# A change to a kernel

A Trainium2 kernel in raw Bass. Each change is traced through the code before it is run; then its result is given, and at the end why.

## The inputs

From the reference program:

~~~python
kernel_name = 'mk_adj_preln_d2_adj_r2_764b65'
~~~

The reference program's inputs, by name, type and shape:

~~~text
x: float32 [16, 512, 256]
adj: float32 [16, 512, 512]
L0_gnn_W1: float32 [512, 256]
L0_gnn_b1: float32 [512]
L0_gnn_gamma: float32 [512]
L0_gnn_beta: float32 [512]
L0_gnn_W2: float32 [256, 512]
L0_gnn_b2: float32 [256]
L1_gnn_Wv: float32 [256, 256]
L1_gnn_bv: float32 [256]
L1_gnn_aw: float32 [512, 1]
L1_gnn_ab: float32 [1]
L1_gnn_Wk: float32 [3, 256, 256]
L1_gnn_bk: float32 [3, 256]
~~~

## The kernel

This version passes the check below. Parts that the changes do not touch are left out, as marked.

~~~python
from contextlib import ExitStack
import math
import concourse.bass as bass
from concourse import mybir
P = 128
F32 = mybir.dt.float32
F32R = mybir.dt.float32r
I32 = mybir.dt.int32
ALU = mybir.AluOpType
ACT = mybir.ActivationFunctionType
FIRST_WAIT = 13
EPS_LN = 1e-5
EPS_ROW = 1e-12
SLOPE = 0.2
MID = (1.0 + SLOPE) / 2
ARM = (1.0 - SLOPE) / 2
class Step:
    def __init__(self, k4, par, k=None, batches=None):
        self.k4 = k4
        self.par = par
        self.k = k
        have = (lambda d: True) if k is None else (lambda d: 0 <= k + d < batches)
        self.here, self.prev, self.prev2, self.next, self.next2 = (have(d) for d in (0, -1, -2, 1, 2))
def at(s, ahead, tile=3):
    return s.k4 + (4 * ahead + tile + 1)
# ... lines 26 to 29 left out
def wait(eng, sem, value):
    if not isinstance(value, int) or value > 0:
        eng.wait_ge(sem, value)
def run_steps(eng, batches, body, setup=None):
    last = batches - 2
# ... lines 35 to 45 left out
def build(nc, x, adj, adj_t, w1_t, b1, gamma, beta, w2_t, b2, wv_t, bv, aw, ab, wk, bk, out):
    NB, C, D = x.shape
    HID = w1_t.shape[1]
    TI = C // P
    TD = D // P
# ... lines 51 to 54 left out
    with ExitStack() as ctx:
        def sb(name, shape, dt):
            return ctx.enter_context(nc.sbuf_tensor(name, [P] + shape, dt))
        def sem(name):
            return ctx.enter_context(nc.semaphore(name))
        ps0 = ctx.enter_context(nc.psum_tensor("ps0", [P, 4, 512], F32))
        ps1 = ctx.enter_context(nc.psum_tensor("ps1", [P, 4, 512], F32))
# ... lines 62 to 64 left out
        inc = sb("inc", [2, TI, C], F32R)
# ... lines 66 to 71 left out
        part_a = sb("part_a", [4, 512], F32R)
# ... lines 73 to 82 left out
        p_lo = sb("p_lo", [TI, D], F32R)
# ... lines 84 to 86 left out
        e_sb = sb("e_sb", [TI, C], F32)
        hw = sb("hw", [C], F32)
        a_hi = sb("a_hi", [TI, C], F32R)
        a_lo = sb("a_lo", [TI, C], F32R)
# ... lines 91 to 109 left out
        sj = sb("sj", [TI], F32)
# ... lines 111 to 113 left out
        si = sb("si", [TI], F32)
# ... lines 115 to 120 left out
        ident = sb("ident", [P], F32)
# ... lines 122 to 154 left out
        pe_m, pe_u, pe_z, pe_nt, pe_y, pe_g, pe_o = (
            sem(n) for n in ("pe_m", "pe_u", "pe_z", "pe_nt", "pe_y", "pe_g", "pe_o"))
        pe_xt, pe_y2, pe_si, pe_y10, pe_p, pe_v = (
# ... lines 158 to 160 left out
        ac_xl, ac_v, ac_xt, ac_y2, ac_abs, ac_er, ac_exp, ac_a, ac_y10, ac_p = (
            sem(n) for n in ("ac_xl", "ac_v", "ac_xt", "ac_y2", "ac_abs", "ac_er", "ac_exp", "ac_a", "ac_y10", "ac_p"))
        po_xb, h_hi_made, h_lo_made, po_skip, po_out, po_y0, po_plo, po_glo = (
            sem(n) for n in ("po_xb", "h_hi_made", "h_lo_made", "po_skip", "po_out", "po_y0",
                             "po_plo", "po_glo"))
        dv_inc, dv_inct, dv_hw, dv_a, dv_alo = (sem(n) for n in ("dv_inc", "dv_inct", "dv_hw", "dv_a", "dv_alo"))
        dv_bec, dv_be, dv_mlo, dv_ulo, dv_dn, dv_z, dv_ntlo, dv_ylo, dv_g, dv_x1 = (
# ... lines 168 to 172 left out
        dv_ahi, dv_vx = sem("dv_ahi"), sem("dv_vx")
        dv_dnt = [sem(f"dv_dnt{i}") for i in range(4)]
        dv_xtlo, dv_y2lo, dv_si, dv_sj, dv_ric, dv_ri, dv_p, dv_v, dv_glo, dv_out = (
            sem(n) for n in ("dv_xtlo", "dv_y2lo", "dv_si", "dv_sj", "dv_ric", "dv_ri", "dv_p", "dv_v",
                             "dv_glo",
                             "dv_out"))
        def f32(ap):
            return ap.bitcast(F32)
# ... lines 181 to 185 left out
        def glo(s, ahead, tile=3):
# ... lines 187 to 195 left out
        def _(sp):
# ... lines 197 to 199 left out
            def load_w_row(s, ahead):
                row = adj_first[bass.ds(s.k4 + 4 * ahead, 1)].broadcast_to([P, C])
                sp.dma_start(w_row[:, :], row).then_inc(ld_wr, 16)
# ... lines 203 to 211 left out
            sp.dma_start(w1_f, w1_t.rearrange("(c p) n -> p c n", p=P)).then_inc(ld_w1, 16)
            sp.dma_start(b2_row[:, :], rows(b2, D)).then_inc(ld_b2, 16)
            sp.dma_start(w2_f, w2_t.rearrange("(c p) n -> p c n", p=P)).then_inc(ld_w2, 16)
# ... lines 215 to 233 left out
            def step(s):
# ... lines 235 to 256 left out
                if s.next and s.k != 0:
                    wait(sp, dv_inc, at(s, 1, 1))
                    load_adj(s, 1, 1)
                    wait(sp, dv_a, at(s, -1))
# ... lines 261 to 267 left out
            sp.wait_ge(st_out, 16 * (NB - 1 + TI))
        @block.gpsimd
        def _(pool):
# ... lines 271 to 276 left out
            pool.memset(ident[:, :], 0.0).then_inc(su_pool, 1)
            pool.wait_ge(su_pool, 2)
            pool.affine_select(out=ident[:, :], in_=ident[:, :], compare_op=ALU.not_equal, fill=1.0, base=0,
                               pattern=[[-1, P]], channel_multiplier=1).then_inc(su_pool, 1)
            pool.memset(f32(y2_hi[:, :, D:D2]), 1.0).then_inc(su_pool, 1)
            def rs_of_pair(s, lo_t):
                hi_t = lo_t + 2
                wait(pool, dv_mvx, at(s, 1, hi_t - 1))
                pool.tensor_scalar(v_x[:, lo_t:hi_t], mv_x[:, lo_t:hi_t, 1], EPS_LN, 1.0, ALU.add,
                                   ALU.mult).then_inc(po_vx, 2)
# ... lines 287 to 289 left out
            def rs_of_x(s):
                lo_t, hi_t = (0 if s.next else TI), (2 * TI if s.prev else TI)
                wait(pool, dv_mvx, at(s, 1))
                pool.tensor_scalar(v_x[:, lo_t:hi_t], mv_x[:, lo_t:hi_t, 1], EPS_LN, 1.0, ALU.add,
                                   ALU.mult).then_inc(po_vx, 4)
# ... lines 295 to 297 left out
            def h_hi_of(s, t):
                pool.tensor_scalar(h_hi[:, t, 0:D], h_f[:, t, :], 1.0, 0.0, ALU.mult,
                                   ALU.add).then_inc(h_hi_made, 1)
            def h_lo_of(s, t):
                wait(pool, h_hi_made, at(s, 1, t))
                pool.tensor_tensor(h_lo[:, t, :], h_f[:, t, :], f32(h_hi[:, t, 0:D]),
                                   ALU.subtract).then_inc(h_lo_made, 1)
            def skip_of(s, t):
                o = 1 - s.par
                wait(pool, ac_hf, at(s, 1, t))
# ... lines 308 to 315 stand in the diff
                if s.next:
                    wait(pool, pe_m, at(s, 0))
                    for t in range(TI):
                        skip_of(s, t)
                        h_hi_of(s, t)
                        h_lo_of(s, t)
            def step(s):
# ... lines 323 to 332 left out
                if s.next and s.k != -1:
                    wait(pool, ld_x, dma_at(s, 0))
                    wait(pool, dv_x1, at(s, -1))
                    for c in range(TI):
                        pool.tensor_tensor(skip[:, o, c, :], xin[:, c, :], b2_row[:, :], ALU.add).then_inc(po_xb, 1)
                if s.k not in (-1, 0):
                    h_parts(s)
                if s.prev2 and s.prev:
                    for t in range(TI - 1):
                        wait(pool, ac_v, at(s, -2, t))
                        pool.tensor_tensor(x1[:, q, t, :], y10[:, t, D:], x1[:, q, t, :], ALU.add).then_inc(po_out, 1)
                if s.here:
                    wait(pool, dv_mvr, at(s, 0))
                    pool.tensor_scalar(v_r[:, :], mv_r[:, :, 1], EPS_LN, 1.0, ALU.add, ALU.mult).then_inc(po_vr, 4)
                    wait(pool, po_vr, at(s, 0))
                    pool.tensor_tensor(rs_r[:, :], v_r[:, :], minus_half[:, 0:TI], ALU.pow).then_inc(po_rsr, 4)
                if s.prev2 and s.prev:
                    for t in range(TI - 1, TI):
                        wait(pool, ac_v, at(s, -2, t))
                        pool.tensor_tensor(x1[:, q, t, :], y10[:, t, D:], x1[:, q, t, :], ALU.add).then_inc(po_out, 1)
# ... lines 353 to 359 left out
                if s.prev and s.here:
                    wait(pool, dv_alo, at(s, -1))
                    y0_of(s)
                if s.here and s.next:
                    for t in range(TI):
                        wait(pool, ac_g, at(s, 0, t))
                        pool.tensor_tensor(g_lo[:, t, :], g_f[:, t, :], f32(g_hi[:, t, :]),
                                           ALU.subtract).then_inc(po_glo, 1)
                if s.k == 0:
                    pool.wait_ge(dv_inct, 2 * TI)
                    for t in range(TI):
                        skip_of(s, t)
                    pool.wait_ge(su_wkhi, 1)
                    wait(pool, dv_x1, at(s, 0))
# ... lines 374 to 386 stand in the diff
                        pool.wait_ge(dv_vx, h + 1)
                        pool.tensor_tensor(rs_x[:, pair], v_x[:, pair], minus_half[:, pair],
                                           ALU.pow).then_inc(po_rsx, 2)
            def setup():
                pool.wait_ge(dv_inct, TI)
                pool.wait_ge(ld_b2, 16)
                for c in range(TI):
                    pool.wait_ge(ld_x0[c // 2], 16)
                    pool.tensor_tensor(skip[:, 0, c, :], xin[:, c, :], b2_row[:, :], ALU.add).then_inc(po_xb, 1)
                for c in range(TI):
                    pool.wait_ge(po_xb, c + 1)
                    pool.wait_ge(ac_hf, c + 1)
                    pool.tensor_tensor(skip[:, 0, c, :], skip[:, 0, c, :], h_f[:, c, :],
                                       ALU.add).then_inc(po_skip, 1)
# ... lines 401 to 404 left out
                pool.tensor_tensor(bk_row[:, :], bk_f[:, 0, :], bk_f[:, 1, :], ALU.add).then_inc(su_rows, 1)
                pool.wait_ge(su_rows, 2)
                pool.tensor_tensor(bk_row[:, :], bk_row[:, :], bk_f[:, 2, :], ALU.add).then_inc(su_rows, 1)
# ... lines 408 to 410 left out
        def _(act):
# ... lines 412 to 426 left out
            def step(s):
                q, o = s.par, 1 - s.par
                if s.here:
                    for d in range(TD):
                        wait(act, pe_u, at(s, 0, 2 * d + 1))
                        act.activation(part_a[:, d, :], ps0[:, d, :], ACT.Copy).then_inc(ac_u, 2)
# ... lines 433 to 446 left out
                def xt_of(t):
                    if s.prev:
                        wait(act, pe_xt, at(s, -1, 2 * t + 1))
                        act.activation(xt_hi[:, t * 512:(t + 1) * 512], ps0[:, t, :], ACT.Copy).then_inc(ac_xt, 2)
# ... lines 451 to 460 left out
                def relu_v(t):
                    if s.prev2 and s.prev:
                        wait(act, dv_v, at(s, -2, t))
                        act.activation(y10[:, t, D:], y10[:, t, D:], ACT.Relu).then_inc(ac_v, 1)
                def y2_of(t):
                    if s.prev:
                        wait(act, pe_y2, at(s, -1, t))
                        act.activation(y2_hi[:, t, 0:D], ps0[:, (t + 2) % 4, 0:D], ACT.Copy).then_inc(ac_y2, 1)
# ... lines 469 to 480 left out
                else:
                    act.wait_ge(su_w2, 1)
                    act.activation(w2_hi[:, :, :], w2_c[:, :, :], ACT.Copy).then_inc(su_w2hi, 1)
# ... lines 484 to 487 left out
                if s.k == 0:
                    act.wait_ge(su_pe, 1)
                    act.activation(c_e[:, :], ps1[:, 2, 0:1], ACT.Identity, bias=ab_c[:, :]).then_inc(su_c, 1)
                    act.activation(c0_row[:, :], ps1[:, 0, 0:D], ACT.Copy).then_inc(su_c, 1)
                    act.activation(wk_f[:, :, D:D2], ps1[:, 1, 0:2 * TD].rearrange("p (a b) -> p a b", a=TD),
                                   ACT.Copy).then_inc(su_wk, 1)
                    act.wait_ge(su_c, 1)
                    act.activation(c_e[:, :], ps1[:, 2, 1:2], ACT.Identity, bias=c_e[:, :]).then_inc(su_c, 1)
# ... lines 496 to 505 left out
                def spread(t):
                    if s.prev:
                        if t == 0:
                            wait(act, pe_si, at(s, -1))
# ... lines 510 to 516 stand in the diff
                        bank = (t + 2) % 4
                        act.activation(e_sb[:, t, :], e_sb[:, t, :], ACT.Exp, bias=sj_mid[:, bank:bank + 1],
                                       scale=ARM).then_inc(ac_exp, 1)
                def eps_of_rows():
                    if s.prev:
                        for h in range(2):
                            act.activation(er[:, 2 * h:2 * h + 2], si[:, 2 - 2 * h:4 - 2 * h], ACT.Exp,
                                           bias=ln_eps[:, :], scale=-MID).then_inc(ac_er, 2)
                def y10_out(t):
                    if s.prev:
                        wait(act, po_out, at(s, -2, t))
                        if t == 0:
                            wait(act, po_plo, at(s, -2))
                        wait(act, pe_y10, at(s, -1, t))
                        act.activation(y10[:, t, :], ps1[:, (t + 1) % 4, :], ACT.Copy).then_inc(ac_y10, 1)
                def nt_hi(t):
                    if s.here:
                        wait(act, pe_nt, at(s, 0, t))
                        act.activation(part_a[:, t, :], ps0[:, t, :], ACT.Copy).then_inc(ac_nt, 1)
                def hi_of_a(t):
                    if s.prev:
                        wait(act, dv_a, at(s, -1, t))
                        act.activation(a_hi[:, t, :], e_sb[:, t, :], ACT.Copy).then_inc(ac_a, 1)
                if s.prev and not s.here:
                    spread(0)
                    spread(1)
                    exp(0)
                    spread(2)
# ... lines 545 to 554 stand in the diff
                    for t in range(TI):
                        wait(act, dv_p, at(s, -1, t))
                        act.activation(p_hi[:, t, :], y10[:, t, 0:D], ACT.Copy).then_inc(ac_p, 1)
                    return
                def y_hi(t):
                    if s.here:
# ... lines 561 to 563 left out
                        act.activation(part_a[:, t, 0:D], ps1[:, (t + 1) % 4, 0:D], ACT.Copy,
# ... lines 565 to 571 left out
                def p_hi_of():
                    if s.prev:
                        for t in range(TI):
                            wait(act, dv_p, at(s, -1, t))
                            act.activation(p_hi[:, t, :], y10[:, t, 0:D], ACT.Copy).then_inc(ac_p, 1)
                def g_hi_of():
                    if s.here:
                        for t in range(TI):
                            wait(act, dv_g, at(s, 0, t))
                            act.activation(g_hi[:, t, :], g_f[:, t, :], ACT.Copy).then_inc(ac_g, 1)
# ... lines 582 to 598 left out
                if s.k == 0:
# ... lines 600 to 607 left out
                    act.activation(wk_hi[:, :, :], wk_f, ACT.Copy).then_inc(su_wkhi, 1)
                    return
                y_hi(0)
                hi_of_a(1)
                y_hi(1)
                hi_of_a(2)
# ... lines 614 to 616 left out
                hi_of_a(3)
                if s.k == -1:
                    m_hi()
                    act.wait_ge(ld_w1, 16)
                    for d in range(TD):
                        act.activation(w1_hi[:, d, :], w1_f[:, d, :], ACT.Copy).then_inc(su_w1hi, 1)
                elif s.next:
                    m_hi()
# ... lines 625 to 632 stand in the diff
            def mm(dst, stationary, moving, first, last):
                return pe.matmul(dst, stationary, moving, start=first, stop=last, skip_group_check=True)
            def col(t):
                return slice(t * P, (t + 1) * P)
            pe.wait_ge(su_pool, 3)
            for _ in range(FIRST_WAIT):
                mm(ps1[:, 3, 0:P], ident[:, :], ident[:, :], True, True)
            pe.wait_ge(su_ones, 3)
            def mean_of_beta():
                pe.wait_ge(su_gb, 2)
                for c in range(TH):
                    mm(ps1[:, 0, 0:D], beta_f[:, c, :], w2_f[:, c, :], c == 0, c == TH - 1)
# ... lines 645 to 659 left out
            def step(s):
                q, o = s.par, 1 - s.par
                if s.here:
                    if s.k != 0:
                        wait(pe, dv_inct, at(s, 0))
                    for d in range(TD):
                        if s.prev2:
                            wait(pe, dv_p, at(s, -2, d))
                        for e in range(TI):
# ... lines 669 to 672 left out
                            mm(ps0[:, d, :], part_b[:, e, d * P:(d + 1) * P], inct[:, q, e, :], e == 0, False)
                            last = mm(ps0[:, d, :], part_b[:, e, D + d * P:D + (d + 1) * P], inct[:, q, e, :],
                                      False, e == TI - 1)
                        last.then_inc(pe_u, 2)
                def v_tile(s, t, ps):
                    if s.prev2:
                        for j in range(TI):
                            if t == 0:
                                wait(pe, po_plo, at(s, -2, j))
                            mm(ps[:, t, 0:D], a_hi[:, j, col(t)], p_hi[:, j, :], j == 0, False)
                            mm(ps[:, t, 0:D], a_hi[:, j, col(t)], p_lo[:, j, :], False, False)
# ... lines 684 to 693 stand in the diff
                    return mm(ps0[:, t, 0:D2], a_lo[:, j, col(t)], y2_hi[:, j, :], False, j == TI - 1)
                if s.prev2 and s.here:
                    wait(pe, dv_x1, at(s, -1))
# ... lines 697 to 719 stand in the diff
                            mean_of_gamma()
                        for d in range(TD):
                            if t == 0:
                                wait(pe, dv_ulo, at(s, 0, 2 * d + 1))
                            if t == 0 and d == 0 and s.prev2:
                                wait(pe, dv_p, at(s, -2))
                            if s.k == 0 and t == 0:
                                pe.wait_ge(su_w1lo, d + 1)
                            u_hi, u_lo = part_a[:, d, col(t)], part_a[:, TD + d, col(t)]
                            mm(ps0[:, t, :], u_hi, w1_hi[:, d, :], d == 0, False)
                            mm(ps0[:, t, :], u_hi, w1_lo[:, d, :], False, False)
                            last = mm(ps0[:, t, :], u_lo, w1_hi[:, d, :], False, d == TD - 1)
# ... lines 732 to 735 left out
                if s.prev:
                    if s.here:
                        wait(pe, ac_xl, at(s, -1))
                    for t in range(2):
                        if s.here:
                            wait(pe, dv_z, at(s, 0, t))
                        else:
                            wait(pe, dv_v, at(s, -2, t))
                            wait(pe, ac_xl, at(s, -1, 2 * t + 1))
                        for j in range(2):
                            for d in range(TD):
                                last = pe.transpose(ps0[:, t, col(2 * j + d)], xl[:, 2 * t + j, col(d)],
                                                    ident[:, :])
                        last.then_inc(pe_xt, 2)
# ... lines 750 to 755 stand in the diff
                    for t in range(TI):
                        bank = (t + 2) % 4
                        if s.here and t < 2:
                            wait(pe, dv_z, at(s, 0, bank))
                        wait(pe, dv_xtlo, at(s, -1, t | 1))
                        for d in range(TD):
                            xt = slice((2 * t + d) * P, (2 * t + d + 1) * P)
                            mm(ps0[:, bank, 0:D2], xt_hi[:, xt], wk_hi[:, d, 0:D2], d == 0, False)
# ... lines 764 to 790 stand in the diff
                        wait(pe, dv_y2lo, at(s, -1))
                        wait(pe, dv_sj, at(s, -1))
                    for t in range(TI):
                        wait(pe, ac_relu, at(s, 0, t))
                        for c in range(TH):
                            last = pe.transpose(ps0[:, t, col(c)], r_sb[:, t, col(c)], ident[:, :])
                        last.then_inc(pe_nt, 1)
                y10_tile(2)
                y10_tile(3)
                if s.here:
# ... lines 801 to 803 left out
                    for t in range(TI):
                        wait(pe, dv_ntlo, at(s, 0, t))
                        if s.prev:
                            wait(pe, ac_y10, at(s, -1, t))
                        bank = (t + 1) % 4
# ... lines 809 to 824 left out
                def m_stage():
                    wait(pe, dv_inc, at(s, 1))
                    wait(pe, h_lo_made, at(s, 1))
                    for t in range(TI):
                        for i in range(TI):
                            mm(ps0[:, t, 0:D2], inc[:, o, i, col(t)], h_hi[:, i, :], i == 0, False)
                            last = mm(ps0[:, t, 0:D], inc[:, o, i, col(t)], h_lo[:, i, :], False, i == TI - 1)
                        last.then_inc(pe_m, 1)
                def g_stage():
                    for t in range(TI):
                        for i in range(TI):
                            if t == 0:
                                wait(pe, dv_ylo, at(s, 0, i))
                            mm(ps1[:, (t + 1) % 4, 0:D], inc[:, q, i, col(t)], part_a[:, i, 0:D], i == 0, False)
# ... lines 839 to 844 stand in the diff
                        if s.next:
                            wait(pe, dv_mlo, at(s, 1, t))
                        else:
                            wait(pe, dv_ntlo, at(s, 0, t))
                        for j in range(TI):
                            if t == 0:
                                wait(pe, ac_a, at(s, -1, j))
                            mm(ps0[:, t, 0:D2], a_hi[:, j, col(t)], y2_hi[:, j, :], j == 0, False)
                            mm(ps0[:, t, 0:D], a_hi[:, j, col(t)], y2_lo[:, j, :], False, False)
                        for j in range(TI):
                            if t == 0:
                                wait(pe, dv_alo, at(s, -1, j))
                            last = mm(ps0[:, t, 0:D2], a_lo[:, j, col(t)], y2_hi[:, j, :], False, j == TI - 1)
                        last.then_inc(pe_p, 1)
# ... lines 859 to 869 stand in the diff
                                wait(pe, ac_a, at(s, -1, j))
                                wait(pe, dv_alo, at(s, -1, j))
                            last = p_part(t, j)
                        last.then_inc(pe_p, 1)
                if s.k == -1:
                    m_first()
                elif s.k == 0:
                    g_stage()
                    m_stage()
                elif s.next:
                    m_stage()
# ... lines 881 to 891 stand in the diff
                    for t in range(TI):
                        for e in range(TI):
                            if t == 0:
                                wait(pe, *glo(s, 0, e))
                            mm(ps1[:, (t + 1) % 4, 0:D], inct[:, q, e, col(t)], g_hi[:, e, :], e == 0, False)
                            last = mm(ps1[:, (t + 1) % 4, 0:D], inct[:, q, e, col(t)], g_lo[:, e, :], False,
                                      e == TI - 1)
                        last.then_inc(pe_o, 1)
            run_steps(pe, NB, step)
        @block.vector
        def _(dve):
            def step(s):
                q, o = s.par, 1 - s.par
                def stats_x(t, ahead):
                    if s.next2 if ahead == 2 else s.next:
                        if s.k == -1:
                            dve.wait_ge(ld_x0[t // 2], 16)
                        elif t == 0:
                            wait(dve, ld_x, dma_at(s, ahead - 1))
                        dve.bn_stats(st_x[:, t, :], xin[:, t, :]).then_inc(dv_stx, 1)
                def sums(t, s=s):
                    if s.next:
# ... lines 914 to 917 left out
                        dve.scalar_tensor_tensor(hw[:, :], f32(inc[:, 1 - s.par, t, :]), 1.0, w_row[:, :], ALU.mult,
                                                 ALU.mult, accum_out=dn_t[:, 0, t:t + 1]).then_inc(dv_hw, 1)
                def adj_of(t):
                    return adj_late[:, t % 2, :] if s.k == -1 and t >= 2 else adj_sb[:, t % 2, :]
                def incidence(t):
                    if s.next:
                        if s.k == -1:
                            dve.wait_ge(ld_a0[t], 16)
                        elif t % 2 == 0:
                            wait(dve, ld_a, half_at(s, 0, t // 2))
                        if t == 0:
                            wait(dve, pe_g, at(s, -1))
                        dve.tensor_scalar(inc[:, o, t], adj_of(t), 0.0, None,
                                          ALU.not_equal).then_inc(dv_inc, 1)
                def u_lo(d, s=s):
                    if s.here:
                        wait(dve, ac_u, at(s, 0, 2 * d + 1))
                        dve.tensor_tensor(part_a[:, TD + d, :], ps0[:, d, :], f32(part_a[:, d, :]),
                                          ALU.subtract).then_inc(dv_ulo, 2)
                def v_tile(t):
                    if s.prev2 and (s.here or not s.prev or t > 1):
# ... lines 939 to 945 stand in the diff
                                                 ALU.mult, ALU.add).then_inc(dv_v, 1)
                        if not s.prev:
                            dve.wait_ge(dv_v, at(s, -2, t))
                            dve.scalar_tensor_tensor(x1[:, q, t, :], y10[:, t, D:], 0.0, x1[:, q, t, :],
                                                     ALU.max, ALU.add).then_inc(dv_out, 1)
                def lo_of_xt(t):
                    if s.prev:
                        wait(dve, ac_xt, at(s, -1, 2 * t + 1))
                        dve.tensor_tensor(xt_lo[:, t * 512:(t + 1) * 512], ps0[:, t, :],
                                          f32(xt_hi[:, t * 512:(t + 1) * 512]), ALU.subtract).then_inc(dv_xtlo, 2)
# ... lines 956 to 961 left out
                def shift_of_x(lo_t, hi_t):
                    wait(dve, po_rsx, at(s, 1, hi_t - 1))
                    dve.scalar_tensor_tensor(nb_x[:, lo_t:hi_t], mv_x[:, lo_t:hi_t, 0], -1.0, rs_x[:, lo_t:hi_t],
                                             ALU.mult, ALU.mult).then_inc(dv_nbx, hi_t - lo_t)
                def norm_x():
# ... lines 967 to 978 left out
                    dve.scalar_tensor_tensor(nb_x[:, lo_t:hi_t], mv_x[:, lo_t:hi_t, 0], -1.0, rs_x[:, lo_t:hi_t],
                                             ALU.mult, ALU.mult).then_inc(dv_nbx, 4)
# ... lines 981 to 993 left out
                def safe_total():
                    dve.wait_ge(dv_dnt[0], at(s, 0))
                    dve.scalar_tensor_tensor(safe, total, 0.0, neg, ALU.max, ALU.add).then_inc(dv_dnt[1], 4)
# ... lines 997 to 999 left out
                def dn_of_total():
                    dve.wait_ge(dv_dnt[2], at(s, 0))
                    dve.tensor_tensor(dn[:, :], inv, pos, ALU.mult).then_inc(dv_dn, 4)
                def z_tile(t):
                    if s.here:
# ... lines 1005 to 1008 left out
                        dve.scalar_tensor_tensor(r_sb[:, t, :], ps0[:, t, :], dn[:, t:t + 1], b1_row[:, :],
                                                 ALU.mult, ALU.add).then_inc(dv_z, 1)
# ... lines 1011 to 1014 left out
                def lo_of_y2(t):
                    if s.prev:
                        wait(dve, ac_y2, at(s, -1, t))
                        dve.tensor_tensor(y2_lo[:, t, :], ps0[:, (t + 2) % 4, 0:D], f32(y2_hi[:, t, 0:D]),
                                          ALU.subtract).then_inc(dv_y2lo, 1)
                def lo_of_nt(t):
                    if s.here:
                        wait(dve, ac_nt, at(s, 0, t))
                        dve.tensor_tensor(part_b[:, t, :], ps0[:, t, :], f32(part_a[:, t, :]),
                                          ALU.subtract).then_inc(dv_ntlo, 1)
                def mult_a(t):
                    if s.prev:
                        wait(dve, ac_exp, at(s, -1, t))
                        dve.tensor_tensor(e_sb[:, t, :], e_sb[:, t, :], adjt_sb[:, o, t, :],
                                          ALU.mult).then_inc(dv_a, 1)
                def lo_of_a(t):
                    if s.prev:
                        wait(dve, ac_a, at(s, -1, t))
                        dve.tensor_tensor(a_lo[:, t, :], e_sb[:, t, :], f32(a_hi[:, t, :]),
                                          ALU.subtract).then_inc(dv_alo, 1)
                def y_lo(t):
                    if s.here:
# ... lines 1037 to 1039 left out
                        dve.scalar_tensor_tensor(part_a[:, t, D:], ps1[:, (t + 1) % 4, 0:D], rs_r[:, t:t + 1],
                                                 f32(part_a[:, t, 0:D]), ALU.mult,
                                                 ALU.subtract).then_inc(dv_ylo, 1)
# ... lines 1043 to 1049 left out
                def m_lo(t):
                    if s.next:
                        wait(dve, ac_m, at(s, 1, t))
                        dve.scalar_tensor_tensor(part_b[:, t, D:], ps0[:, t, 0:D], be[:, o, t:t + 1],
                                                 f32(part_b[:, t, 0:D]), ALU.mult, ALU.subtract).then_inc(dv_mlo, 1)
# ... lines 1055 to 1063 left out
                def row_sums(tiles, made):
                    dve.wait_ge(ac_er, at(s, -1))
                    dve.tensor_tensor(ri_t[:, tiles], ps0[:, tiles, D], er[:, tiles], ALU.add).then_inc(dv_ric, made)
                def p_tile(t):
                    dve.scalar_tensor_tensor(y10[:, t, 0:D], ps0[:, t, 0:D], ri[:, o, t:t + 1], y10[:, t, 0:D],
                                             ALU.mult, ALU.add).then_inc(dv_p, 1)
                def p_out():
                    wait(dve, pe_p, at(s, -1))
                    row_sums(slice(0, TI), 4)
                    dve.wait_ge(dv_ric, at(s, -1))
                    dve.reciprocal(ri[:, o, :], ri_t[:, :]).then_inc(dv_ri, 4)
                    wait(dve, ac_y10, at(s, -1))
                    dve.wait_ge(dv_ri, at(s, -1))
                    for t in range(TI):
                        p_tile(t)
                def g_out():
                    wait(dve, pe_xt, at(s, -1))
                    for t in range(TI):
                        wait(dve, pe_g, at(s, 0, t))
                        dve.scalar_tensor_tensor(g_f[:, t, :], ps1[:, (t + 1) % 4, 0:D], be[:, q, t:t + 1],
                                                 c0_row[:, :], ALU.mult, ALU.add).then_inc(dv_g, 1)
# ... lines 1085 to 1097 left out
                def x1_tile(t):
# ... lines 1099 to 1102 left out
                    dve.scalar_tensor_tensor(x1[:, q, t, :], ps1[:, (t + 1) % 4, 0:D], dn[:, t:t + 1],
                                             skip[:, q, t, :], ALU.mult, ALU.add).then_inc(dv_x1, 1)
                def stats_x1(t):
                    dve.wait_ge(dv_x1, at(s, 0, t))
# ... lines 1107 to 1117 left out
                def first_loads():
                    def h_lo_of(t):
                        wait(dve, ac_hf, at(s, 1, t))
                        wait(dve, h_hi_made, at(s, 1, t))
                        dve.tensor_tensor(h_lo[:, t, :], h_f[:, t, :], f32(h_hi[:, t, 0:D]),
                                          ALU.subtract).then_inc(h_lo_made, 1)
# ... lines 1124 to 1158 left out
                def w1_lo_of(d):
                    dve.wait_ge(su_w1hi, d + 1)
                    dve.tensor_tensor(w1_lo[:, d, :], w1_f[:, d, :], f32(w1_hi[:, d, :]),
                                      ALU.subtract).then_inc(su_w1lo, 1)
                def first_step():
# ... lines 1164 to 1179 left out
                    for c in range(TH):
                        last = dve.scalar_tensor_tensor(w2_c[:, c, :], w2_f[:, c, :], gam_c[:, c:c + 1],
# ... lines 1182 to 1188 left out
                    dve.tensor_tensor(w2_lo[:, :, :], w2_c[:, :, :], f32(w2_hi[:, :, :]), ALU.subtract).then_inc(su_w2lo, 1)
# ... lines 1190 to 1233 left out
                if s.next or s.here:
                    chain = norm_x()
                elif s.prev:
                    for h in range(2):
                        pair = slice(TI + 2 * h, TI + 2 * h + 2)
# ... lines 1239 to 1246 stand in the diff
                    next(chain, None)
                    incidence(1)
                    next(chain, None)
                    if s.here:
                        sign_of_total()
# ... lines 1252 to 1291 left out
                z_tile(3)
                stats_r(2)
                lo_of_xt(0)
                stats_r(3)
                if s.here:
# ... lines 1297 to 1321 stand in the diff
                if s.here:
                    sums(1)
                    mult_a(0)
                    lo_of_nt(0)
                    mult_a(1)
                    lo_of_nt(1)
                    lo_of_nt(2)
                    mult_a(2)
# ... lines 1330 to 1332 left out
                    lo_of_a(0)
                    mult_a(3)
                    y_lo(0)
                    lo_of_a(1)
                    y_lo(1)
                    lo_of_a(2)
                    y_lo(2)
                    y_lo(3)
                    lo_of_a(3)
                elif s.prev:
                    last_scores()
                sums(2)
                stats_x(0, 2)
                sums(3)
                m_parts()
# ... lines 1348 to 1354 stand in the diff
                        wait(dve, ac_y10, at(s, -1, t))
                        wait(dve, pe_p, at(s, -1, t))
                        row_sums(slice(t, t + 1), 1)
                        dve.wait_ge(dv_ric, at(s, -1, t))
                        dve.reciprocal(ri[:, o, t:t + 1], ri_t[:, t:t + 1]).then_inc(dv_ri, 1)
# ... lines 1360 to 1364 left out
                    stats_x(t, 2)
                if s.next:
                    p_out()
                if s.here and not s.next:
                    for t in range(TI):
# ... lines 1370 to 1377 stand in the diff
def kernel(x, adj, L0_gnn_W1, L0_gnn_b1, L0_gnn_gamma, L0_gnn_beta, L0_gnn_W2, L0_gnn_b2,
           L1_gnn_Wv, L1_gnn_bv, L1_gnn_aw, L1_gnn_ab, L1_gnn_Wk, L1_gnn_bk):
    import numpy as np
    import concourse.bacc as bacc
    from concourse.bass_utils import run_bass_kernel_spmd
    def columns(v):
        return np.asarray(v).reshape(-1, P).T
    adj = np.asarray(adj)
    data = {
# ... lines 1387 to 1390 left out
        "aw": np.asarray(L1_gnn_aw).reshape(2, -1, P).transpose(2, 1, 0), "ab": L1_gnn_ab,
# ... lines 1392 to 1403 left out
~~~

## The check

Each version is built for the chip and then run in the instruction-level simulator with its race detector on. The run must end, and the outputs must be finite and agree with the reference within bounds. A version can fail by a data race, a semaphore race, a deadlock, NaN or inf, wrong values, a read of memory that it has not written, or a refusal by the build. The simulator fills memory that was never written with NaN and refuses most reads of bytes that still belong to an earlier tile.

## Change 1, to the kernel above

~~~diff
--- before.py
+++ after.py
@@ -308,8 +308,8 @@
                 wait(pool, po_xb, at(s, 1, t))
                 pool.tensor_tensor(skip[:, o, t, :], skip[:, o, t, :], h_f[:, t, :],
                                    ALU.add).then_inc(po_skip, 1)
-            def y0_of(s):
-                for t in range(TI):
+            def y0_of(s, tiles=range(TI)):
+                for t in tiles:
                     wait(pool, ac_y10, at(s, -1, t))
                     pool.tensor_tensor(y10[:, t, D:], y10[:, t, D:], bk_row[:, :], ALU.add).then_inc(po_y0, 1)
             def h_parts(s):
@@ -374,13 +374,15 @@
                     for d in range(TD):
                         pool.tensor_tensor(wk_lo[:, d, :], wk_f[:, d, :], f32(wk_hi[:, d, :]),
                                            ALU.subtract).then_inc(su_wklo, 1)
+                if s.prev and not s.here:
+                    y0_of(s, range(2))
                 if s.prev:
                     for t in range(TI):
                         wait(pool, ac_p, at(s, -1, t))
                         pool.tensor_tensor(p_lo[:, t, :], y10[:, t, 0:D], f32(p_hi[:, t, :]),
                                            ALU.subtract).then_inc(po_plo, 1)
                 if s.prev and not s.here:
-                    y0_of(s)
+                    y0_of(s, range(2, TI))
                 if s.here and not s.next:
                     for h in range(2):
                         pair = slice(TI + 2 * h, TI + 2 * h + 2)
@@ -510,7 +512,8 @@
                             wait(act, dv_sj, at(s, -1))
                             wait(act, dv_alo, at(s, -2))
                         bank = (t + 2) % 4
-                        act.activation(e_sb[:, t, :], ps1[:, 0, :], ACT.Abs, bias=sj[:, bank:bank + 1]).then_inc(ac_abs, 1)
+                        row = ps1[:, 0, :] if s.here else ps0[:, 3, :]
+                        act.activation(e_sb[:, t, :], row, ACT.Abs, bias=sj[:, bank:bank + 1]).then_inc(ac_abs, 1)
                 def exp(t):
                     if s.prev:
                         wait(act, ac_abs, at(s, -1, t))
@@ -545,10 +548,11 @@
                     spread(3)
                     exp(1)
                     exp(2)
+                    wait(act, dv_a, at(s, -1, 1))
+                    act.activation(a_hi[:, 1, :], e_sb[:, 1, :], ACT.Copy).then_inc(ac_a, 2)
                     exp(3)
-                    for t in (2, 3):
-                        wait(act, dv_a, at(s, -1, t))
-                        act.activation(a_hi[:, t, :], e_sb[:, t, :], ACT.Copy).then_inc(ac_a, 3 if t == 2 else 1)
+                    hi_of_a(2)
+                    hi_of_a(3)
                     eps_of_rows()
                     for t in range(TI):
                         y10_out(t)
@@ -625,8 +629,8 @@
                     g_hi_of()
                     p_hi_of()
                 else:
+                    g_hi_of()
                     p_hi_of()
-                    g_hi_of()
             run_steps(act, NB, step)
         @block.tensor
         def _(pe):
@@ -684,10 +688,25 @@
                         for j in range(TI):
                             last = mm(ps[:, t, 0:D], a_lo[:, j, col(t)], p_hi[:, j, :], False, j == TI - 1)
                         last.then_inc(pe_v, 1)
-                def v_part(t, j):
+                def v_of_p_hi(t, j):
                     mm(ps1[:, t, 0:D], a_hi[:, j, col(t)], p_hi[:, j, :], j == 0, False)
                     mm(ps1[:, t, 0:D], a_lo[:, j, col(t)], p_hi[:, j, :], False, False)
-                    return mm(ps1[:, t, 0:D], a_hi[:, j, col(t)], p_lo[:, j, :], False, j == TI - 1)
+                def v_last():
+                    wait(pe, ac_y10, at(s, -2))
+                    for j in range(2):
+                        wait(pe, ac_p, at(s, -2, j))
+                        for t in range(TI):
+                            v_of_p_hi(t, j)
+                    for t in range(TI):
+                        for j in range(2, TI):
+                            if t == 0:
+                                wait(pe, ac_p, at(s, -2, j))
+                            v_of_p_hi(t, j)
+                        for j in range(TI):
+                            if t == 0:
+                                wait(pe, po_plo, at(s, -2, j))
+                            last = mm(ps1[:, t, 0:D], a_hi[:, j, col(t)], p_lo[:, j, :], False, j == TI - 1)
+                        last.then_inc(pe_v, 1)
                 def p_part(t, j):
                     mm(ps0[:, t, 0:D2], a_hi[:, j, col(t)], y2_hi[:, j, :], j == 0, False)
                     mm(ps0[:, t, 0:D], a_hi[:, j, col(t)], y2_lo[:, j, :], False, False)
@@ -697,23 +716,13 @@
                     v_tile(s, 0, ps1)
                     v_tile(s, 1, ps1)
                 elif s.prev2 and s.prev:
+                    wait(pe, dv_p, at(s, -2))
+                    v_tile(s, 0, ps0)
                     v_tile(s, 1, ps0)
                     wait(pe, dv_x1, at(s, -1, 1))
                     v_tile(s, 2, ps1)
-                    wait(pe, dv_x1, at(s, -1, 2))
-                    v_tile(s, 3, ps1)
                 elif s.prev2:
-                    wait(pe, ac_y10, at(s, -2))
-                    for j in range(2):
-                        wait(pe, po_plo, at(s, -2, j))
-                        for t in range(TI):
-                            v_part(t, j)
-                    for t in range(TI):
-                        for j in range(2, TI):
-                            if t == 0:
-                                wait(pe, po_plo, at(s, -2, j))
-                            last = v_part(t, j)
-                        last.then_inc(pe_v, 1)
+                    v_last()
                 if s.here:
                     for t in range(TI):
                         if s.k == 0 and t == 2:
@@ -750,6 +759,9 @@
                 if s.here:
                     v_tile(s, 2, ps1)
                     v_tile(s, 3, ps1)
+                elif s.prev2 and s.prev:
+                    wait(pe, dv_x1, at(s, -1, 2))
+                    v_tile(s, 3, ps1)
                 if s.prev:
                     if s.k == 1:
                         pe.wait_ge(su_wklo, TD)
@@ -764,27 +776,38 @@
                             mm(ps0[:, bank, 0:D2], xt_hi[:, xt], wk_lo[:, d, 0:D2], False, False)
                             last = mm(ps0[:, bank, 0:D2], xt_lo[:, xt], wk_hi[:, d, 0:D2], False, d == TD - 1)
                         last.then_inc(pe_y2, 1)
-                def y10_tile(t):
+                def y10_tile(t, parts=range(TD)):
                     if s.prev:
                         if t < 3:
                             wait(pe, dv_v, at(s, -2, t + 1))
-                        else:
+                        elif s.here:
                             wait(pe, ac_abs, at(s, -1))
                         bank = (t + 1) % 4
-                        for d in range(TD):
+                        for d in parts:
                             xt = slice((2 * t + d) * P, (2 * t + d + 1) * P)
                             mm(ps1[:, bank, :], xt_hi[:, xt], wk_hi[:, d, D2:WX], d == 0, False)
                             mm(ps1[:, bank, :], xt_hi[:, xt], wk_lo[:, d, D2:WX], False, False)
                             last = mm(ps1[:, bank, :], xt_lo[:, xt], wk_hi[:, d, D2:WX], False, d == TD - 1)
-                        last.then_inc(pe_y10, 1)
-                y10_tile(0)
-                if s.prev:
+                        if TD - 1 in parts:
+                            last.then_inc(pe_y10, 1)
+                def row_of_si(row):
+                    wait(pe, dv_si, at(s, -1))
+                    for t in range(TI):
+                        column = si[:, (t + 2) % 4:(t + 2) % 4 + 1].broadcast_to([P, P])
+                        last = pe.transpose(row[:, col(t)], column, ident[:, :])
+                    last.then_inc(pe_si, 4)
+                if s.prev and not s.here:
+                    y10_tile(0, range(1))
+                    wait(pe, dv_sj, at(s, -1))
+                    wait(pe, dv_y2lo, at(s, -1, 1))
+                    row_of_si(ps0[:, 3, :])
                     wait(pe, dv_v, at(s, -2, 0))
-                    wait(pe, dv_si, at(s, -1))
-                    for t in range(TI):
-                        column = si[:, (t + 2) % 4:(t + 2) % 4 + 1].broadcast_to([P, P])
-                        last = pe.transpose(ps1[:, 0, col(t)], column, ident[:, :])
-                    last.then_inc(pe_si, 4)
+                    y10_tile(0, range(1, TD))
+                else:
+                    y10_tile(0)
+                    if s.prev:
+                        wait(pe, dv_v, at(s, -2, 0))
+                        row_of_si(ps1[:, 0, :])
                 y10_tile(1)
                 if s.here:
                     if s.prev:
@@ -839,6 +862,21 @@
                             last = mm(ps1[:, (t + 1) % 4, 0:D], inc[:, q, i, col(t)], part_a[:, i, D:], False,
                                       i == TI - 1)
                         last.then_inc(pe_g, 1)
+                def g_last():
+                    def part(t, i):
+                        mm(ps1[:, (t + 1) % 4, 0:D], inc[:, q, i, col(t)], part_a[:, i, 0:D], i == 0, False)
+                        return mm(ps1[:, (t + 1) % 4, 0:D], inc[:, q, i, col(t)], part_a[:, i, D:], False,
+                                  i == TI - 1)
+                    wait(pe, dv_ylo, at(s, 0, 2))
+                    for i in range(3):
+                        for t in range(3):
+                            part(t, i)
+                    wait(pe, dv_ylo, at(s, 0, 3))
+                    for t in range(3):
+                        part(t, 3).then_inc(pe_g, 1)
+                    for i in range(TI):
+                        last = part(3, i)
+                    last.then_inc(pe_g, 1)
                 def p_stage():
                     wait(pe, dv_y2lo, at(s, -1))
                     for t in range(TI):
@@ -859,11 +897,16 @@
                 def p_last():
                     wait(pe, dv_sj, at(s, -1))
                     wait(pe, dv_y2lo, at(s, -1))
-                    for j in range(2):
-                        wait(pe, dv_ahi, j + 1)
-                        wait(pe, dv_alo, at(s, -1, j))
-                        for t in range(TI):
-                            p_part(t, j)
+                    wait(pe, dv_ahi, 1)
+                    wait(pe, dv_alo, at(s, -1, 0))
+                    for t in range(3):
+                        p_part(t, 0)
+                    wait(pe, ac_abs, at(s, -1))
+                    p_part(3, 0)
+                    wait(pe, ac_a, at(s, -1, 1))
+                    wait(pe, dv_alo, at(s, -1, 1))
+                    for t in range(TI):
+                        p_part(t, 1)
                     for t in range(TI):
                         for j in range(2, TI):
                             if t == 0:
@@ -881,11 +924,8 @@
                     g_stage()
                     p_stage()
                 elif s.here:
+                    g_last()
                     p_stage()
-                    g_stage()
-                    ahead = Step(4 * s.k + 4, o, s.k + 1, NB)
-                    wait(pe, dv_p, at(s, -1))
-                    v_tile(ahead, 0, ps0)
                 elif s.prev:
                     p_last()
                 if s.here:
@@ -939,7 +979,9 @@
                         v_out(s, t, ps1)
                 def v_out(s, t, ps):
                     if s.prev2:
-                        if t == 0:
+                        if not s.prev:
+                            wait(dve, po_y0, at(s, -2, t))
+                        elif t == 0:
                             wait(dve, po_y0, at(s, -2))
                         wait(dve, pe_v, at(s, -2, t))
                         dve.scalar_tensor_tensor(y10[:, t, D:], ps[:, t, 0:D], ri[:, s.par, t:t + 1], y10[:, t, D:],
@@ -1239,8 +1281,8 @@
                         dve.wait_ge(po_rsx, at(s, 1, 2 * h + 1))
                         dve.scalar_tensor_tensor(nb_x[:, pair], mv_x[:, pair, 0], -1.0, rs_x[:, pair], ALU.mult,
                                                  ALU.mult).then_inc(dv_nbx, 2)
-                        if h == 0:
-                            v_out(s, 1, ps0)
+                        v_out(s, h, ps0)
+                    v_tile(2)
                 def opening_of_steps():
                     next(chain, None)
                     incidence(0)
@@ -1297,25 +1339,31 @@
                     for _ in norm_r():
                         pass
                 lo_of_xt(1)
-                v_tile(2)
+                if s.here or not s.prev:
+                    v_tile(2)
                 v_tile(3)
-                for t in range(TI):
+                for t in range(TI if s.here else TI - 1):
                     lo_of_y2(t)
                 if s.prev:
+                    if not s.here:
+                        wait(dve, ac_y2, at(s, -1))
                     dve.tensor_copy(si[:, :], ps0[:, :, D + 1]).then_inc(dv_si, 4)
                     dve.tensor_scalar(sj[:, :], ps0[:, :, D], c_e[:, 0:1], None, ALU.add)
                     dve.tensor_scalar(sj_mid[:, :], ps0[:, :, D], c_e[:, 0:1], MID, ALU.add,
                                       ALU.mult).then_inc(dv_sj, 4)
+                    if not s.here:
+                        lo_of_y2(3)
                 def last_scores():
-                    for t in range(2):
-                        mult_a(t)
-                        dve.wait_ge(dv_a, at(s, -1, t))
-                        dve.tensor_scalar(a_hi[:, t, :], e_sb[:, t, :], 1.0, 0.0, ALU.mult,
-                                          ALU.add).then_inc(dv_ahi, 1)
-                        dve.wait_ge(dv_ahi, t + 1)
-                        dve.tensor_tensor(a_lo[:, t, :], e_sb[:, t, :], f32(a_hi[:, t, :]),
-                                          ALU.subtract).then_inc(dv_alo, 1)
+                    mult_a(0)
+                    dve.wait_ge(dv_a, at(s, -1, 0))
+                    dve.tensor_scalar(a_hi[:, 0, :], e_sb[:, 0, :], 1.0, 0.0, ALU.mult,
+                                      ALU.add).then_inc(dv_ahi, 1)
+                    dve.wait_ge(dv_ahi, 1)
+                    dve.tensor_tensor(a_lo[:, 0, :], e_sb[:, 0, :], f32(a_hi[:, 0, :]),
+                                      ALU.subtract).then_inc(dv_alo, 1)
+                    mult_a(1)
                     mult_a(2)
+                    lo_of_a(1)
                     mult_a(3)
                     lo_of_a(2)
                     lo_of_a(3)
@@ -1348,7 +1396,6 @@
                 if s.here and s.next:
                     g_out()
                 elif s.here:
-                    p_out()
                     g_out()
                 elif s.prev:
                     for t in range(TI):
@@ -1370,8 +1417,7 @@
                         wait(dve, ac_g, at(s, 0, t))
                         dve.tensor_tensor(g_lo[:, t, :], g_f[:, t, :], f32(g_hi[:, t, :]),
                                           ALU.subtract).then_inc(dv_glo, 1)
-                    ahead = Step(4 * s.k + 4, o, s.k + 1, NB)
-                    v_out(ahead, 0, ps0)
+                    p_out()
                 if s.here:
                     x1_out()
             run_steps(dve, NB, step)
~~~

### Trace

1. Hunks in order.
 - Pool: `y0_of(s, tiles)`; in the drain step (`s.prev and not s.here`) tiles 0-1 move before the `p_lo` loop, tiles 2-3 stay after it.
 - Act: `spread` reads `ps0[:, 3, :]` instead of `ps1[:, 0, :]` in that step; `a_hi[:, 1]` is now made on Act with `ac_a` +2; `g_hi_of` precedes `p_hi_of` in the last `here` step.
 - PE: `v_last` replaces the j-loop; v tiles 0 and 3 move; `y10_tile` gains parts; `row_of_si` writes ps0 bank 3; `g_last` is new; `p_last` is re-waited; `ahead` is dropped.
 - DVE: `v_out` waits `po_y0` per tile; `v_out(s, h, ps0)` and `v_tile(2)` move; `lo_of_y2(3)` comes after si/sj; `last_scores` is rewritten; `p_out` moves after the `g_lo` loop.

2. Names of the steps. Let L be the step with `here and not next` (k=NB-1), M the next (`prev and not here`, `prev2` true), N the last (`prev2`, `not prev`). `at(s, ahead, tile)` is k4+4*ahead+tile+1.

3. Count of `ac_a`. Before, tiles 2 and 3 gave 3 and 1, tiles 0-1 being DVE's. Now +2 comes with tile 1, then `hi_of_a(2)` +1 and `hi_of_a(3)` +1, which totals 4. `wait(pe, ac_a, at(s,-1,1))` needs base+2: met only by tile 1's +2. DVE `lo_of_a(1)` waits the same value. `a_hi[:, 0]` is still DVE's under `dv_ahi` 1. The counts agree, and no wait for `dv_ahi` 2 is left.

4. Can Act and DVE deadlock over scores? Act: spread 0,1, exp 0, spread 2,3, exp 1,2, wait `dv_a` tile 1, a_hi 1, exp 3, a_hi 2, 3. DVE: mult 0, a_hi 0, a_lo 0, mult 1, mult 2, lo 1, mult 3, lo 2, lo 3. Mult 2 needs exp 2, issued before Act's wait; mult 3 needs exp 3, which follows a_hi 1, which needs mult 1. There is no cycle. `lo_of_a(1)` reads e_sb 1 only.

5. Bank 3 of ps0 in M. y2 tile t uses bank (t+2)%4: t=0 bank 2, 1 bank 3, 2 bank 0, 3 bank 1. Readers of bank 3: y2_of(1) on Act, `lo_of_y2(1)`, and the si/sj copies over all banks' columns D, D+1. `row_of_si` waits `dv_sj` (full) and `dv_y2lo` tile 1. The sj copy follows si on DVE and carries the increment, while the middle `sj` copy has none; all three precede `dv_sj` in the in-order queue. Act's y2_of(1) precedes `dv_y2lo` by `ac_y2`. Bank 3 is free then.

6. `lo_of_y2(3)` reads ps0 bank (3+2)%4=1, after sj. Before si DVE waits `ac_y2` at(s,-1), all four, so pe_y2 is through and Act's reads end before DVE reads the same banks. `dv_y2lo` counts tiles 0,1,2 then 3 in order, so tile 1 means base+2. PE writing bank 3 while DVE reads bank 1 is no collision: the Trainium skill counts collisions by bank and quadrant.

7. `row_of_si` to spread. Spread waits `pe_si` and `dv_sj`, then reads bank 3. The next writer of bank 3 is `p_part(3, 0)`; `wait(pe, ac_abs, at(s,-1))` precedes it. `y10_tile(3)` used the `ac_abs` wait for ps1 bank 0; in M ps1 bank 0 is no longer spread's. For t=3 bank is 0: its earlier users are v tiles. Who guards it?

8. The v tiles in M: tiles 0, 1 into ps0 banks 0, 1; tiles 2, 3 into ps1 banks 2, 3. y10 banks: tile 0 bank 1, tile 1 bank 2, tile 2 bank 3, tile 3 bank 0 of ps1. ps1 banks 0 and 1 were last read in L by x1 (x1_tile t from bank (t+1)%4): bank 1 t=0, bank 2 t=1, bank 3 t=2, bank 0 t=3. v tile 2 in bank 2 waits `dv_x1` 1, tile 3 in bank 3 waits `dv_x1` tile 2. Bank 0 needs `dv_x1` tile 3 of L: y10_tile(3) comes after `row_of_si`'s wait on `dv_sj` in M, and DVE's sj is after all x1 of L. y10 tile 0 in bank 1 comes after the `dv_x1` tile 1 wait. Closed.

9. y10_tile(0, range(1)) starts after `wait dv_v at(s,-2,1)`, then row_of_si, then the parts d=1..TD-1 with `first` only for d==0. TD is 2, since D2 fits one bank with 2*TD columns and transposes at col(2*j+d). Is `pe_y10` raised only when TD-1 is in parts: once. The transposes land in ps0 bank 3 and so clear no bits of ps1 bank 1. y10_tile(1) waits `dv_v` tile 2 before writing bank 2, y10_tile(2) `dv_v` tile 3 before bank 3; matching v tiles 2 and 3.

10. Does PE `wait dv_v tile 1` hang? In M DVE at the opening: `v_out(s,0,ps0)`, `v_out(s,1,ps0)`, then `v_tile(2)`, which per its printed guard runs for t>1. They need `pe_v` 1..3; PE gives tiles 0, 1, 2 at its start, tile 3 after the xt transposes. `pe_xt` for t waits `dv_v` tile t and `ac_xl`; ac_xl of a tile needs nb_x, which needs `dv_nbx` for its half: h=0 issues nb_x 0, then v_out 0, then nb_x 1, v_out 1. Fine. `v_tile(3)` on DVE follows `lo_of_xt(1)`, needing `ac_xt` and pe_xt, issued before v tile 3 on PE. Ordering is consistent. ps0 transposes into banks 0, 1 wait `dv_v` tile 0, 1: closed.

11. v tile inputs in M: `wait dv_p at(s,-2)` all of L's p_out, then `po_plo` tiles. L's p_out moved after g_lo. v tile 0 writes ps0 bank 0, last read by p_out of L through `row_sums` and p_tile: closed by the dv_p wait. `p_hi` of L comes from Act `p_hi_of` after `g_hi_of`. `po_plo` implies `ac_p`.

12. L's cycle. PE: g_last, p_stage, then the pe_o matmuls waiting glo. DVE: g_out waits `pe_g`, then g_lo loop waits `ac_g`, then p_out waits `pe_p`, `ac_y10`, then x1. Act: g_hi, then p_hi. Pool in L: `p_lo` waits ac_p; it no longer precedes anything DVE needs before p_out. p_stage waits `dv_ntlo` in place of `dv_mlo`, both early, and `ac_a`, `dv_alo`. Does g_last's write of ps1 collide with y10? Banks t+1: tiles 0..2 banks 1,2,3; y tiles used the same banks, read by y_hi and y_lo. The `dv_ylo` tile 2 wait covers banks 1,2,3 by DVE's order y_lo 0,1,2. Part(3,·) in bank 0 comes after `dv_ylo` tile 3. DVE's y_lo t follows Act's y_hi t by the left-out wait, presumably as part_a is read there. Closed as printed.

13. Interleaved groups in g_last lie in separate banks, `first` at i==0 for each: i=0 loops all t first. `pe_g` rises thrice plus one, total 4, in t order. In `inc[:, q, i]` the tile index is the same as g_stage.

14. g_out waits `pe_xt at(s,-1)`; g_f perhaps shares memory with xt; `y10` matmuls read xt before: pe_g follows them. Does g_f share the buffer read by p_stage? p_stage reads a_hi, a_lo, y2; previously g_stage followed p_stage in L, but in middle steps g_stage precedes p_stage while g_out precedes p_out, so the same sharing is already exercised in steps k<NB-1. x1's bank: pe_o writes ps1 after waiting g_lo, each after g_f read. Good.

15. v_last in N: j=0,1 `ac_p` waits, p_hi products, then p_lo after `po_plo`. Tile 0 j=2,3 wait `ac_p`. ps1 banks: `ac_y10` frees them. a_lo for j is covered: `pe_p` follows it, and p follows pe_p. The flags: first j==0 p_hi, last j==3 p_lo; every t has its first at j=0. Act's p_hi in M raises ac_p 1 per tile.

16. Pool's `y0_of(s, 0..1)` in M: writes y10[:, t, D:] after `ac_y10` t. p_tile touches 0:D only. `v_out` in N waits `po_y0` tile t: counts 1,2 from the first, 3,4 later, all on Pool in order. Tiles 0,1 earlier than p_lo: `ac_y10` needs Act's y10_out, before p_hi; y10_out(t) waits `po_out at(s,-2,t)` and `po_plo at(s,-2)`. Pool in M: po_out for tiles 0..3 stand earlier, and `po_plo at(s,-2)` is L's. No cycle. In M those po_out need ac_v for tile t, after dv_v: fine.

17. DVE writing `y10[:, 0, D:]` in M for v tile 0 (formerly in L, into `ahead`): it waits `po_y0 at(s,-2)`, and its `ri[:, s.par]` equals L's `o` half. Act relu_v(0) waits dv_v tile 0. Its count order in `dv_v` is kept 0,1,2,3.

18. Weighing. The riskiest new access is `row_of_si` into ps0 bank 3 against the scores and p_part(3, 0); the `dv_sj`, `dv_y2lo` and `ac_abs` waits close it. The left-out Act order around y2_of, relu_v and xt_of in M cannot be seen in full. The forecast is a pass.

Verdict before the run: it passes the check (chance of passing: 77 in 100).

### Result

The version passed the check. It also gave the right result on a Trainium2 chip.

## Why change 1 passed

A near version failed with a data race:

~~~text
PsumBankConflict: PSUM bank conflict (core 0): Activation READ(ps1) and the earlier PE WRITE(ps1) both use PSUM bank 4, partitions 0-31, and nothing orders them: the earlier instruction is PE instruction #5625 and engine Activation is only synchronized with PE instructions through #5606.
Prior Instruction I-4059 :  PE Matmult out=[dt.float32@ps1_set:[[2048, 128], [1, 512]]] in=[dt.float32r@wk_hi_set+1028:[[1540, 128], [1, 512]], dt.float32r@xt_hi_set+896:[[1024, 128], [1, 128]]] start_tensor_calc=False stop_tensor_calc=False tile_size=(128, 128) tile_position=(0, 0) 
[cut]
~~~

From that version to this one:

~~~diff
--- before.py
+++ after.py
@@ -513,5 +513,6 @@
                             wait(act, dv_alo, at(s, -2))
                         bank = (t + 2) % 4
-                        act.activation(e_sb[:, t, :], ps1[:, 0, :], ACT.Abs, bias=sj[:, bank:bank + 1]).then_inc(ac_abs, 1)
+                        row = ps1[:, 0, :] if s.here else ps0[:, 3, :]
+                        act.activation(e_sb[:, t, :], row, ACT.Abs, bias=sj[:, bank:bank + 1]).then_inc(ac_abs, 1)
                 def exp(t):
                     if s.prev:
~~~

The break would most easily come in the step where `s.prev and not s.here`. There `y10_tile(3)` writes `ps1` bank (3+1)%4 = 0, and the change gates its `wait(pe, ac_abs, at(s, -1))` with `elif s.here`. A spread still reading `ps1[:, 0, :]` would then race that write.

The near version is exactly that. Its prior write has moving operand `wk_hi` at +1028 = 770+258, which is d=1 from `D2`. Its stationary operand is `xt_hi` at +896 = 7*128, which is t=3, d=1. The matmul is therefore in `y10_tile(3)`. PSUM bank 4 is bank 0 of `ps1`, behind the four of `ps0`. Activation was synchronized only through PE #5606, and the write is #5625.

Here `row = ps1[:, 0, :] if s.here else ps0[:, 3, :]` makes spread read the bank that `row_of_si(ps0[:, 3, :])` fills. That fill comes after `dv_sj` and `dv_y2lo` tile 1, so y2's readers of the bank are done. The bank's next writer, `p_part(3, 0)`, follows a new `wait(pe, ac_abs, at(s, -1))`.

The deciding rule is that two engines on one bank and quadrant need an order. It is in the message and in the Trainium skill's PSUM page.

The trace in hindsight. The forecast was right. Steps 5 and 7 decided it: the row moved to `ps0` bank 3, fenced by `dv_sj`, `dv_y2lo` and `ac_abs`, so `y10_tile(3)` no longer needs the old wait. The near version's message names that very matmul.

Step 7 is false in "its earlier users are v tiles": in that step the v tiles use `ps0` banks 0 and 1 and `ps1` banks 2 and 3, and the earlier reader of `ps1` bank 0 is `x1_tile(3)`. Step 8 supplies this. Step 5 is loose on the increment: the `sj_mid` copy raises `dv_sj`, and the `sj` copy raises nothing.

Step 9's "TD is 2" was inferred loosely; the message's 1540 = 2*770 bears it out. Step 12 ("presumably") and step 14 ("perhaps shares") leaned on left-out lines. The simulator run found no fault there or in the left-out Act order named in step 18, which does not show that each guess is true; the chip run gave the right result.

To carry over. When a change drops a wait for some steps because a score row moves to another PSUM bank, check that both the writer and every reader use the new bank in those steps, and that the bank's next writer waits for the readers.
